# A change to a kernel

A Trainium2 kernel in raw Bass. Each change is traced through the code before it is run; then its result is given, and at the end why.

## The inputs

From the reference program:

~~~python
kernel_name = 'mk_dlrm_tower_d1_rec_r8_62ba59'
~~~

The reference program's inputs, by name, type and shape:

~~~text
dense_ctx: float32 [512, 16]
ids: int32 [512, 32]
tbl_0: float32 [1250, 16]
tbl_1: float32 [125000, 16]
tbl_2: float32 [125000, 16]
tbl_3: float32 [1000, 16]
tbl_4: float32 [1000, 16]
tbl_5: float32 [12500, 16]
tbl_6: float32 [12500, 16]
tbl_7: float32 [1250, 16]
tbl_8: float32 [12500, 16]
tbl_9: float32 [12500, 16]
tbl_10: float32 [12500, 16]
tbl_11: float32 [12500, 16]
tbl_12: float32 [12500, 16]
tbl_13: float32 [125000, 16]
tbl_14: float32 [12500, 16]
tbl_15: float32 [1250, 16]
tbl_16: float32 [125000, 16]
tbl_17: float32 [12500, 16]
tbl_18: float32 [1250, 16]
tbl_19: float32 [1250, 16]
tbl_20: float32 [1000, 16]
tbl_21: float32 [125000, 16]
tbl_22: float32 [125000, 16]
tbl_23: float32 [12500, 16]
tbl_24: float32 [1000, 16]
tbl_25: float32 [1250, 16]
tbl_26: float32 [1000, 16]
tbl_27: float32 [12500, 16]
tbl_28: float32 [1250, 16]
tbl_29: float32 [1000, 16]
tbl_30: float32 [1250, 16]
tbl_31: float32 [12500, 16]
W_top1: float32 [208, 512]
b_top1: float32 [512]
W_top2: float32 [512, 256]
b_top2: float32 [256]
W_top3: float32 [256, 1]
L0_rec_W0: float32 [32, 32, 64]
L0_rec_W1: float32 [32, 64, 64]
L0_rec_W2: float32 [32, 64, 64]
~~~

## The kernel

This version passes the check below.

~~~python
from contextlib import ExitStack
import numpy as np
import concourse.bass as bass
from concourse import mybir
F32 = mybir.dt.float32
BF16 = mybir.dt.bfloat16
I32 = mybir.dt.int32
ALU = mybir.AluOpType
ACT = mybir.ActivationFunctionType
AX_X = mybir.AxisListType.X
B, M, D, H = 512, 32, 16, 64
P = 128
NT = B // P
CH = 512
DC = CH // P
PAIR = 2 * CH
NPAIR = D * P // PAIR
OUT1, OUT2, NCTX = 512, 256, 16
T1 = 5
T2 = M * H // P
PARTS = 3
DMA_TILES = (3, 4, 5, 6, 7, 8, 9, 10, 11, 12, 13, 14, 15)
KEPT_TILES = tuple(t for t in range(T2) if t not in DMA_TILES)
ORDER2 = (3, 4, 5, 0, 6, 7, 8, 1, 9, 10, 11, 2, 12, 13, 14, 15)
ORDER3 = DMA_TILES + KEPT_TILES
POOL_TILES = {("L2", 0): (5, 8, 11), ("L3", 0): (5, 8, 11, 14, 0),
              ("L2", 1): (5, 8, 11), ("L3", 1): (5, 8, 11, 14, 0)}
DVE_SLOTS = 6
POOL_SLOTS = 4
BC_SLOTS = 3
GATHERS_FIRST = 16
TURN_AT, HI_AT, REST_AT, MID_AT, LO_AT, KEEP_AT = 3, 4, 7, 8, 9, 9
AHEAD = (13, 14, 15)
SUM3_AT = 4
def fill_order():
    order = []
    for j in range(2):
        order += [("bc", j, t) for t in ORDER2 if t in KEPT_TILES]
        order += [("rep", j + 1, 0)] + [("shift", j + 1, t) for t in range(T1)]
    return order + [("none", 2, 0)] * (-len(order) % BC_SLOTS)
FILLS = fill_order()
REAL_FILLS = [x for x in FILLS if x[0] != "none"]
FIRST_FILLS = 1 + T1
COPIES = [x for x in FILLS if x[0] in ("bc", "rep")]
PRODUCTS = [(layer, j, t) for j in range(2) for layer, order in (("L2", ORDER2), ("L3", ORDER3)) for t in order]
DVE_PRODUCTS = [x for x in PRODUCTS if x[2] not in POOL_TILES[x[:2]]]
POOL_PRODUCTS = [x for x in PRODUCTS if x[2] in POOL_TILES[x[:2]]]
assert len(AHEAD) == BC_SLOTS
assert len(DVE_PRODUCTS) % DVE_SLOTS == 0 and len(POOL_PRODUCTS) % POOL_SLOTS == 0
assert all(("L2", j, ORDER2[-1]) in DVE_PRODUCTS and ("L3", j, ORDER3[-1]) in DVE_PRODUCTS for j in range(2))
assert all(x in DVE_PRODUCTS for x in PRODUCTS if x[0] == "L2" and x[2] in KEPT_TILES)
def interaction_tower(nc, ids, tables, sel, ident, w0a, w0b, w1, w2, ctx_t,
                      wt1, bt1, wt2, bt2, wt3, x_dram, out):
    with ExitStack() as ctx:
        def sb(name, shape, dt=F32):
            return ctx.enter_context(nc.sbuf_tensor(name, shape, dt))
        def sem(name):
            return ctx.enter_context(nc.semaphore(name))
        idx = sb("idx", [P, M], I32)
        emb = sb("emb", [P, M, D])
        sel_sb = sb("sel_sb", [PARTS * M, sel.shape[1]], BF16)
        id_sb = sb("id_sb", [P, P])
        x_hi = sb("x_hi", [P, CH], BF16)
        x_mid = sb("x_mid", [P, CH], BF16)
        x_lo = sb("x_lo", [P, CH], BF16)
        x_rest = sb("x_rest", [P, CH])
        xp = sb("xp", [PARTS * M, 2, PAIR], BF16)
        x_rep = sb("x_rep", [P, PAIR])
        x_all = sb("x_all", [P, CH])
        x_bc = sb("x_bc", [P, T2, PAIR])
        xk1 = sb("xk1", [P, PAIR])
        xk2 = sb("xk2", [P, PAIR])
        z1 = sb("z1", [P, T1, PAIR])
        z = sb("z", [P, DVE_SLOTS, PAIR])
        zp = sb("zp", [P, POOL_SLOTS, PAIR])
        relu = sb("relu", [P, 2, CH])
        sums = sb("sums", [P, 2, 3, B])
        w0_sb = sb("w0_sb", [P, T1, H])
        w0b_sb = sb("w0b_sb", [P, T1 - 1, H])
        w1_sb = sb("w1_sb", [P, T2, H])
        w2_sb = sb("w2_sb", [P, T2, H])
        wt1a_sb = sb("wt1a_sb", [P, OUT1])
        wt1b_sb = sb("wt1b_sb", [H + NCTX, OUT1])
        wt2_sb = sb("wt2_sb", [P, OUT1 // P, OUT2])
        wt3_sb = sb("wt3_sb", [P, OUT2 // P])
        bt1_sb = sb("bt1_sb", [P, OUT1 // P])
        bt2_sb = sb("bt2_sb", [P, OUT2 // P])
        h_a = sb("h_a", [P, B])
        h_b = sb("h_b", [H + NCTX, B])
        h1 = x_bc[:, 0:2, :].rearrange("p a (c b) -> p (a c) b", b=B)
        h2 = x_bc[:, 2, :].rearrange("p (c b) -> p c b", b=B)
        upper = x_bc[0:H, 3:5, :].rearrange("p a (c b) -> p (a c) b", b=B)[:, 0:3, :]
        y_sb = x_bc[0:1, 5, 0:B]
        acc = ctx.enter_context(nc.psum_tensor("acc", [P, 2, CH], F32))
        bc = ctx.enter_context(nc.psum_tensor("bc", [P, BC_SLOTS, PAIR], F32))
        s_idx = sem("idx_loaded")
        s_go = sem("gathers_may_start")
        s_gathered = sem("rows_gathered")
        s_const = sem("x_constants_loaded")
        s_w = sem("layer_weights_loaded")
        s_wt = sem("tower_weights_loaded")
        s_w0 = sem("w0_folded")
        s_turned = sem("rows_turned")
        s_hi = sem("hi_split")
        s_rest = sem("rest_left")
        s_mid = sem("mid_split")
        s_lo = sem("lo_split")
        s_xp = [sem(f"parts_in_place_{j}") for j in range(2)]
        s_fill = sem("psum_filled")
        s_copy = sem("replica_copied")
        s_all = sem("x_all_ready")
        s_dram = sem("x_in_dram")
        s_xd = {t: sem(f"replica_{t}_loaded") for t in DMA_TILES}
        s_z1 = sem("layer1_products")
        s_z = sem("products_by_vector")
        s_zp = sem("products_by_gpsimd")
        s_used = sem("vector_products_used")
        s_zp_used = sem("gpsimd_products_used")
        s_layer1 = sem("layer1_accumulated")
        s_xk = {n: sem(f"xk{n}_ready") for n in (1, 2)}
        s_relu = {n: sem(f"relu{n}_ready") for n in (1, 2, 3)}
        s_sum = sem("dims_summed")
        s_fold = sem("pairs_folded")
        s_upper = sem("upper_moved")
        s_h = sem("tower_input_ready")
        s_m1 = sem("tower1_accumulated")
        s_h1 = sem("tower1_ready")
        s_m2 = sem("tower2_accumulated")
        s_h2 = sem("tower2_ready")
        s_m3 = sem("tower3_accumulated")
        s_y = sem("y_ready")
        s_out = sem("out_written")
        block = ctx.enter_context(nc.Block())
        def filled(r, kind, j, t=0):
            return FIRST_FILLS + r * len(REAL_FILLS) + REAL_FILLS.index((kind, j, t)) + 1
        def copied(r, kind, j, t=0):
            return 1 + r * len(COPIES) + COPIES.index((kind, j, t)) + 1
        def product(r, layer, j, t):
            return r * len(DVE_PRODUCTS) + DVE_PRODUCTS.index((layer, j, t)) + 1
        def pool_product(r, layer, j, t):
            return r * len(POOL_PRODUCTS) + POOL_PRODUCTS.index((layer, j, t)) + 1
        def product1(r, j, t):
            return T1 * (2 * r + j) + t + 1
        def parts(r, j):
            return 16 * 2 * PARTS * (r + 1 + j // 2)
        def used(r, layer, j, t):
            return DVE_SLOTS + product(r, layer, j, t)
        def pair(r, j):
            return 2 * r + j + 1
        def fill_slot(kind, j, t=0):
            return FILLS.index((kind, j, t)) % BC_SLOTS
        def product_slot(layer, j, t):
            return DVE_PRODUCTS.index((layer, j, t)) % DVE_SLOTS
        def pool_slot(layer, j, t):
            return POOL_PRODUCTS.index((layer, j, t)) % POOL_SLOTS
        def wait_replica(eng, r, layer, j, t):
            if t in DMA_TILES:
                eng.wait_ge(s_xd[t], 16 * 2 * pair(r, j))
            else:
                eng.wait_ge(s_copy, copied(r, "bc", j, t))
        def rows_of(t):
            return P if t < T1 - 1 else M
        @block.sync
        def _(sp):
            def load_indices(tile):
                sp.dma_start(idx[:], ids.rearrange("(t p) f -> t p f", p=P)[tile]).then_inc(s_idx, 16)
            def place_parts(j, chunks=(0, 1)):
                for c in chunks:
                    for n, part in enumerate((x_hi, x_mid, x_lo)):
                        q = (2 * j + c) * M
                        sp.dma_start(xp[n * M:(n + 1) * M, j, c * CH:(c + 1) * CH],
                                     part[q:q + M, :]).then_inc(s_xp[j], 16)
            load_indices(0)
            sp.dma_start(sel_sb[:], sel).then_inc(s_const, 16)
            sp.dma_start(id_sb[:], ident).then_inc(s_const, 16)
            sp.dma_start(w0_sb[:, 0:T1 - 1, :], w0a[:, 0:T1 - 1, :]).then_inc(s_w, 16)
            sp.dma_start(w0_sb[0:M, T1 - 1, :], w0a[0:M, T1 - 1, :]).then_inc(s_w, 16)
            sp.dma_start(w0b_sb[:], w0b).then_inc(s_w, 16)
            sp.dma_start(w1_sb[:], w1.rearrange("m h k -> (m h) k").rearrange("(t p) k -> p t k", p=P)
                         ).then_inc(s_w, 16)
            sp.dma_start(w2_sb[:], w2.rearrange("m h k -> (m h) k").rearrange("(t p) k -> p t k", p=P)
                         ).then_inc(s_w, 16)
            sp.dma_start(wt1a_sb[:], wt1[0:P, :]).then_inc(s_wt, 16)
            sp.dma_start(wt1b_sb[:], wt1[P:P + H + NCTX, :]).then_inc(s_wt, 16)
            sp.dma_start(wt2_sb[:], wt2.rearrange("(t p) n -> p t n", p=P)).then_inc(s_wt, 16)
            sp.dma_start(wt3_sb[:], wt3).then_inc(s_wt, 16)
            sp.dma_start(bt1_sb[:], bt1).then_inc(s_wt, 16)
            sp.dma_start(bt2_sb[:], bt2).then_inc(s_wt, 16)
            sp.dma_start(h_b[H:H + NCTX, :], ctx_t).then_inc(s_wt, 16)
            def store_x(tile):
                sp.wait_ge(s_all, tile + 1)
                for c in range(2 * PAIR // CH):
                    sp.dma_start(x_dram[tile, :, c * CH:(c + 1) * CH], x_all[c * M:(c + 1) * M, :]
                                 ).then_inc(s_dram, 16)
            def load_replicas(tile, j, t):
                for q in range(2):
                    row = x_dram[tile, 2 * t + q:2 * t + q + 1, j * PAIR:(j + 1) * PAIR]
                    sp.dma_start(x_bc[q * H:(q + 1) * H, t, :], row.to_broadcast([H, PAIR])
                                 ).then_inc(s_xd[t], 16)
            def next_replicas(r, j, tile):
                for t in DMA_TILES:
                    if ("L3", j, t) in DVE_PRODUCTS:
                        sp.wait_ge(s_z, product(r, "L3", j, t))
                    else:
                        sp.wait_ge(s_zp, pool_product(r, "L3", j, t))
                    load_replicas(tile, 1 - j, t)
            sp.wait_ge(s_gathered, 16 * M)
            load_indices(1)
            sp.wait_ge(s_lo, 1)
            place_parts(0)
            store_x(0)
            sp.wait_ge(s_dram, 16 * 4)
            for t in DMA_TILES:
                load_replicas(0, 0, t)
            place_parts(1)
            def round_(r, load, more):
                if more:
                    sp.wait_ge(s_gathered, 16 * M * (r + 2))
                if load:
                    load_indices(r + 2)
                next_replicas(r, 0, r)
                if not more:
                    return
                sp.wait_ge(s_lo, r + 2)
                sp.wait_ge(s_fill, filled(r, "bc", 0, KEPT_TILES[-1]))
                place_parts(0)
                store_x(r + 1)
                sp.wait_ge(s_fill, filled(r, "bc", 1, KEPT_TILES[-1]))
                place_parts(1, (0,))
                sp.wait_ge(s_dram, 16 * 4 * (r + 2))
                place_parts(1, (1,))
                next_replicas(r, 1, r + 1)
            with sp.Fori(0, NT - 2) as r:
                round_(r, True, True)
            round_(NT - 2, False, True)
            round_(NT - 1, False, False)
            sp.wait_ge(s_y, 1)
            sp.dma_start(out.rearrange("b n -> n b"), y_sb).then_inc(s_out, 16)
            sp.wait_ge(s_out, 16)
        @block.gpsimd
        def _(pool):
            def gather(first, last):
                for f in range(first, last):
                    nc.gpsimd.indirect_dma_start(
                        emb[:, f, :], None, tables[f],
                        bass.IndirectOffsetOnAxis(idx[:, f:f + 1], axis=0)).then_inc(s_gathered, 16)
            def multiply(r, layer, j):
                xk, s_ready = (xk1, s_xk[1]) if layer == "L2" else (xk2, s_xk[2])
                pool.wait_ge(s_ready, 4 * pair(r, j))
                for which, _, t in [x for x in POOL_PRODUCTS if x[:2] == (layer, j)]:
                    wait_replica(pool, r, layer, j, t)
                    pool.wait_ge(s_zp_used, pool_product(r, layer, j, t))
                    nc.gpsimd.tensor_tensor(zp[:, pool_slot(layer, j, t), :], x_bc[:, t, :], xk[:],
                                            ALU.mult).then_inc(s_zp, 1)
            def start_gather(tile):
                pool.wait_ge(s_turned, tile)
                pool.wait_ge(s_idx, 16 * (tile + 1))
                nc.gpsimd.sem_inc(s_go, 1)
                gather(0, GATHERS_FIRST)
            def round_(r, rest, more):
                multiply(r, "L2", 0)
                if rest:
                    gather(GATHERS_FIRST, M)
                multiply(r, "L3", 0)
                multiply(r, "L2", 1)
                if more:
                    start_gather(r + 2)
                multiply(r, "L3", 1)
            pool.wait_ge(s_idx, 16)
            gather(0, M)
            start_gather(1)
            with pool.Fori(0, NT - 2) as r:
                round_(r, True, True)
            round_(NT - 2, True, False)
            round_(NT - 1, False, False)
        @block.scalar
        def _(act):
            def copy_bc(r, j, t):
                act.wait_ge(s_z, product(r, "L2", j, t))
                nc.scalar.activation(x_bc[:, t, :], bc[:, fill_slot("bc", j, t), :], ACT.Copy).then_inc(s_copy, 1)
            def copy_rep(r, j):
                act.wait_ge(s_fill, filled(r, "rep", j))
                nc.scalar.activation(x_rep[:], bc[:, fill_slot("rep", j), :], ACT.Copy).then_inc(s_copy, 1)
            def split_hi(n):
                act.wait_ge(s_turned, n)
                nc.scalar.activation(x_hi[:], acc[:, 0, :], ACT.Copy).then_inc(s_hi, 1)
            def keep_x(n):
                act.wait_ge(s_rest, n)
                nc.scalar.activation(x_all[:], acc[:, 0, :], ACT.Copy).then_inc(s_all, 1)
            def split_mid(n):
                act.wait_ge(s_rest, n)
                nc.scalar.activation(x_mid[:], x_rest[:], ACT.Copy).then_inc(s_mid, 1)
            def evacuate(layer, at):
                if layer < 3:
                    xk = (xk1, xk2)[layer - 1]
                    for c in range(2):
                        for half in range(2):
                            nc.scalar.activation(xk[half * H:(half + 1) * H, c * CH:(c + 1) * CH],
                                                 acc[c * H:(c + 1) * H, at, :], ACT.Relu).then_inc(s_xk[layer], 1)
                nc.scalar.activation(relu[:, at, :], acc[:, at, :], ACT.Relu).then_inc(s_relu[layer], 1)
            def pass_(r, j, more, turn):
                for n, t in enumerate(ORDER2):
                    if t in KEPT_TILES:
                        copy_bc(r, j, t)
                    if turn and n == HI_AT:
                        split_hi(r + 2)
                    if turn and n == MID_AT:
                        split_mid(r + 2)
                    if turn and n == KEEP_AT:
                        act.wait_ge(s_dram, 16 * 4 * (r + 1))
                        keep_x(r + 2)
                if more:
                    copy_rep(r, j + 1)
                act.wait_ge(s_used, used(r, "L2", j, ORDER2[-1]))
                evacuate(2, j)
                if more:
                    act.wait_ge(s_layer1, pair(r, j + 1))
                    evacuate(1, 1 - j)
                act.wait_ge(s_used, used(r, "L3", j, ORDER3[-1]))
                evacuate(3, j)
            split_hi(1)
            split_mid(1)
            keep_x(1)
            copy_rep(-1, 2)
            act.wait_ge(s_layer1, 1)
            evacuate(1, 0)
            with act.Fori(0, NT - 1) as r:
                pass_(r, 0, True, False)
                pass_(r, 1, True, True)
            pass_(NT - 1, 0, True, False)
            pass_(NT - 1, 1, False, False)
            act.wait_ge(s_fold, 1)
            nc.scalar.activation(upper, sums[H:P, 0, :, :], ACT.Copy).then_inc(s_upper, 1)
            act.wait_ge(s_wt, 16 * 7)
            for n in range(OUT1 // P):
                act.wait_ge(s_m1, n + 1)
                nc.scalar.activation(h1[:, n, :], bc[:, n // 2, (n % 2) * B:(n % 2 + 1) * B], ACT.Relu,
                                     bias=bt1_sb[:, n:n + 1]).then_inc(s_h1, 1)
            for n in range(OUT2 // P):
                act.wait_ge(s_m2, n + 1)
                nc.scalar.activation(h2[:, n, :], bc[:, 2, n * B:(n + 1) * B], ACT.Relu,
                                     bias=bt2_sb[:, n:n + 1]).then_inc(s_h2, 1)
            act.wait_ge(s_m3, 1)
            nc.scalar.activation(y_sb, acc[0:1, 0, :], ACT.Copy).then_inc(s_y, 1)
        @block.vector
        def _(dve):
            def subtract_hi(n):
                dve.wait_ge(s_hi, n)
                nc.vector.tensor_tensor(x_rest[:], acc[:, 0, :], x_hi[:], ALU.subtract).then_inc(s_rest, 1)
            def split_lo(n):
                dve.wait_ge(s_mid, n)
                nc.vector.tensor_tensor(x_lo[:], x_rest[:], x_mid[:], ALU.subtract).then_inc(s_lo, 1)
            def sum_dims(layer, n, j, tile):
                dve.wait_ge(s_relu[layer], n)
                nc.vector.tensor_reduce(sums[:, j, layer - 1, bass.ts(tile, P)],
                                        relu[:, j, :].rearrange("p (d b) -> p b d", b=P),
                                        AX_X, ALU.add).then_inc(s_sum, 1)
            def multiply1(t, n_fill, slot):
                rows = rows_of(t)
                dve.wait_ge(s_fill, n_fill)
                nc.vector.tensor_tensor(z1[0:rows, t, :], bc[0:rows, slot, :], x_rep[0:rows, :],
                                        ALU.mult).then_inc(s_z1, 1)
            def multiply(r, layer, j, t):
                dve.wait_ge(s_used, product(r, layer, j, t))
                out_z = z[:, product_slot(layer, j, t), :]
                if layer == "L2" and t in KEPT_TILES:
                    dve.wait_ge(s_fill, filled(r, "bc", j, t))
                    x = bc[:, fill_slot("bc", j, t), :]
                else:
                    wait_replica(dve, r, layer, j, t)
                    x = x_bc[:, t, :]
                nc.vector.tensor_tensor(out_z, x, (xk1 if layer == "L2" else xk2)[:], ALU.mult).then_inc(s_z, 1)
            def layer2(r, j, steps, turn=False):
                if 0 in steps:
                    dve.wait_ge(s_xk[1], 4 * pair(r, j))
                for n in steps:
                    if ("L2", j, ORDER2[n]) in DVE_PRODUCTS:
                        multiply(r, "L2", j, ORDER2[n])
                    if turn and n == REST_AT:
                        subtract_hi(r + 2)
                    if turn and n == LO_AT:
                        split_lo(r + 2)
            def layers1_and_3(r, j, more):
                if more:
                    dve.wait_ge(s_copy, copied(r, "rep", j + 1))
                    for t in range(T1):
                        multiply1(t, filled(r, "shift", j + 1, t), fill_slot("shift", j + 1, t))
                dve.wait_ge(s_xk[2], 4 * pair(r, j))
                for n, t in enumerate(ORDER3):
                    if ("L3", j, t) in DVE_PRODUCTS:
                        multiply(r, "L3", j, t)
                    if n == 1:
                        sum_dims(2, pair(r, j), j, r)
                    if more and n == 4:
                        sum_dims(1, pair(r, j + 1), 1 - j, r if j == 0 else r + 1)
            def round_(r, more):
                layer2(r, 0, range(SUM3_AT + 1, T2))
                layers1_and_3(r, 0, True)
                layer2(r, 1, range(SUM3_AT + 1))
                sum_dims(3, pair(r, 0), 0, r)
                layer2(r, 1, range(SUM3_AT + 1, T2), more)
                layers1_and_3(r, 1, more)
                if more:
                    layer2(r + 1, 0, range(SUM3_AT + 1))
                sum_dims(3, pair(r, 1), 1, r)
            dve.wait_ge(s_w, 16 * 5)
            for q, rows, t in ((M, M, 0), (2 * M, 2 * M, 0), (0, M, 1)):
                w, wb = w0_sb[q:q + rows, t:T1 - 1, :], w0b_sb[q:q + rows, t:, :]
                nc.vector.tensor_tensor(w, w, wb, ALU.add).then_inc(s_w0, 1)
            subtract_hi(1)
            split_lo(1)
            dve.wait_ge(s_copy, 1)
            for t in range(T1):
                multiply1(t, filled(-1, "shift", 2, t), fill_slot("shift", 2, t))
            layer2(0, 0, range(SUM3_AT + 1))
            sum_dims(1, 1, 0, 0)
            with dve.Fori(0, NT - 1) as r:
                round_(r, True)
            round_(NT - 1, False)
            dve.wait_ge(s_sum, 6 * NT)
            nc.vector.tensor_tensor(sums[:, 0, :, :], sums[:, 0, :, :], sums[:, 1, :, :],
                                    ALU.add).then_inc(s_fold, 1)
            dve.wait_ge(s_fold, 1)
            dve.wait_ge(s_upper, 1)
            for n, dst in enumerate((h_a[0:H, :], h_a[H:P, :], h_b[0:H, :])):
                nc.vector.tensor_tensor(dst, sums[0:H, 0, n, :], upper[:, n, :], ALU.add).then_inc(s_h, 1)
        @block.tensor
        def _(pe):
            def turn(tile):
                pe.wait_ge(s_gathered, 16 * M * (tile + 1))
                for dd, c in np.ndindex(DC, D // DC):
                    d = c * DC + dd
                    mm = nc.tensor.matmul(acc[c * M:(c + 1) * M, 0, dd * P:(dd + 1) * P], emb[:, :, d],
                                          id_sb[:], start=True, stop=True)
                mm.then_inc(s_turned, 1)
            def replicate(slot, kind, j, t):
                n = {"rep": 0, "shift": 1 + t, "bc": 1 + T1 + t}[kind]
                for c in range(2):
                    mm = nc.tensor.matmul(bc[:, slot, c * CH:(c + 1) * CH], sel_sb[:, n * P:(n + 1) * P],
                                          xp[:, j % 2, c * CH:(c + 1) * CH], start=True, stop=True)
                mm.then_inc(s_fill, 1)
            def fill(r, n):
                if FILLS[n % len(FILLS)][0] == "none":
                    return
                kind, j, t = FILLS[n - BC_SLOTS]
                if kind in ("bc", "rep"):
                    pe.wait_ge(s_copy, copied(r, kind, j, t))
                if kind == "shift":
                    pe.wait_ge(s_z1, product1(r, j, t))
                kind, j, t = FILLS[n % len(FILLS)]
                if kind == "rep":
                    pe.wait_ge(s_xp[j % 2], parts(r, j))
                replicate(n % BC_SLOTS, kind, j, t)
            def fill_after(r, kind, j, t, more):
                n = FILLS.index((kind, j, t)) + BC_SLOTS
                if more or n < FILLS.index(("rep", 2, 0)):
                    fill(r, n)
            def accumulate(zt, w, at, first, last):
                for c in range(2):
                    mm = nc.tensor.matmul(acc[c * H:(c + 1) * H, at, :], w, zt[:, c * CH:(c + 1) * CH],
                                          start=first, stop=last)
                return mm
            def layer23(r, layer, j, t, n):
                w = (w1_sb if layer == "L2" else w2_sb)[:, t, :]
                if (layer, j, t) in DVE_PRODUCTS:
                    pe.wait_ge(s_z, product(r, layer, j, t))
                    zt, s_done = z[:, product_slot(layer, j, t), :], s_used
                else:
                    pe.wait_ge(s_zp, pool_product(r, layer, j, t))
                    zt, s_done = zp[:, pool_slot(layer, j, t), :], s_zp_used
                accumulate(zt, w, j, n == 0, n == T2 - 1).then_inc(s_done, 1)
            def layer1(r, j, more):
                fill_after(r, "rep", j, 0, more)
                for t in range(T1):
                    pe.wait_ge(s_z1, product1(r, j, t))
                    rows = rows_of(t)
                    mm = accumulate(z1[0:rows, t, :], w0_sb[0:rows, t, :], j % 2, t == 0, t == T1 - 1)
                    if t == T1 - 1:
                        mm.then_inc(s_layer1, 1)
                    fill_after(r, "shift", j, t, more)
                if j == 2:
                    for n, (kind, _, _) in enumerate(FILLS):
                        if kind == "none":
                            fill(r, n + BC_SLOTS)
            def pass_(r, j, more, with_turn):
                pe.wait_ge(s_relu[1], pair(r, j))
                for n, t in enumerate(ORDER2):
                    layer23(r, "L2", j, t, n)
                    if t in KEPT_TILES and FILLS[FILLS.index(("bc", j, t)) + BC_SLOTS][0] == "bc":
                        fill_after(r, "bc", j, t, more)
                    if n in AHEAD and (more or j == 0):
                        fill(r, FILLS.index(("rep", j + 1, 0)) + AHEAD.index(n))
                    if with_turn and n == TURN_AT:
                        pe.wait_ge(s_relu[3], pair(r, 0))
                        turn(r + 1)
                if j == 0:
                    layer1(r, 1, more)
                elif more:
                    pe.wait_ge(s_all, r + 2)
                    layer1(r, 2, more)
                pe.wait_ge(s_relu[2], pair(r, j))
                for n, t in enumerate(ORDER3):
                    layer23(r, "L3", j, t, n)
            pe.wait_ge(s_const, 16 * 2)
            turn(0)
            pe.wait_ge(s_xp[0], parts(-1, 2))
            for n, (kind, j, t) in enumerate(FILLS):
                if (kind, j) == ("rep", 2) or (kind, j) == ("shift", 2) and t < BC_SLOTS - 1:
                    mm = replicate(n % BC_SLOTS, kind, j, t)
            pe.wait_ge(s_w, 16 * 5)
            pe.wait_ge(s_w0, 3)
            nc.tensor.sem_inc(s_used, DVE_SLOTS)
            nc.tensor.sem_inc(s_zp_used, POOL_SLOTS)
            layer1(-1, 2, True)
            with pe.Fori(0, NT - 1) as r:
                pass_(r, 0, True, False)
                pass_(r, 1, True, True)
            pass_(NT - 1, 0, False, False)
            pass_(NT - 1, 1, False, False)
            pe.wait_ge(s_wt, 16 * 7)
            pe.wait_ge(s_h, 3)
            for n in range(OUT1 // P):
                dst = bc[:, n // 2, (n % 2) * B:(n % 2 + 1) * B]
                nc.tensor.matmul(dst, wt1a_sb[:, n * P:(n + 1) * P], h_a[:], start=True, stop=False)
                nc.tensor.matmul(dst, wt1b_sb[:, n * P:(n + 1) * P], h_b[:], start=False,
                                 stop=True).then_inc(s_m1, 1)
            for n in range(OUT2 // P):
                for c in range(OUT1 // P):
                    pe.wait_ge(s_h1, c + 1)
                    mm = nc.tensor.matmul(bc[:, 2, n * B:(n + 1) * B], wt2_sb[:, c, n * P:(n + 1) * P],
                                          h1[:, c, :], start=(c == 0), stop=(c == OUT1 // P - 1))
                mm.then_inc(s_m2, 1)
            for c in range(OUT2 // P):
                pe.wait_ge(s_h2, c + 1)
                mm = nc.tensor.matmul(acc[0:1, 0, :], wt3_sb[:, c:c + 1], h2[:, c, :],
                                      start=(c == 0), stop=(c == OUT2 // P - 1))
            mm.then_inc(s_m3, 1)
def selections():
    q = np.arange(P)
    rows = [q % M]
    rows += [(q % M + 4 * t + q // M) % M for t in range(T1)]
    rows += [2 * t + q // H for t in range(T2)]
    return np.concatenate([(np.arange(PARTS * M)[:, None] % M == r[None, :]) for r in rows], axis=1)
def kernel(**inputs):
    import ml_dtypes
    import concourse.bacc as bacc
    from concourse.bass_utils import run_bass_kernel_spmd
    nc = bacc.Bacc("TRN2", target_bir_lowering=False, num_devices=1)
    arrays = {}
    def give(name, a):
        a = np.ascontiguousarray(a)
        arrays[name] = a
        return nc.dram_tensor(name, a.shape, mybir.dt.from_np(a.dtype), kind="ExternalInput").ap()
    w0 = np.asarray(inputs["L0_rec_W0"])
    m = np.arange(M)
    shift = np.arange(M // 2 + 1)[:, None]
    direct = w0[m[None, :], (m[None, :] + shift) % M]
    mirror = w0[(m[None, :] + shift) % M, m[None, :]]
    tiled = [a[:16].reshape(4, P, H).transpose(1, 0, 2) for a in (direct, mirror)]
    last = direct[M // 2, np.arange(P) % M][:, None, :]
    args = [
        give("ids_dram", inputs["ids"]),
        [give(f"tbl_{f}_dram", inputs[f"tbl_{f}"]) for f in range(M)],
        give("sel_dram", selections().astype(ml_dtypes.bfloat16)),
        give("ident_dram", np.eye(P, dtype=np.float32)),
        give("w0a_dram", np.concatenate([tiled[0], last], axis=1)),
        give("w0b_dram", tiled[1]),
        give("w1_dram", inputs["L0_rec_W1"]),
        give("w2_dram", inputs["L0_rec_W2"]),
        give("ctx_dram", np.asarray(inputs["dense_ctx"]).T),
        give("wt1_dram", inputs["W_top1"]),
        give("bt1_dram", np.asarray(inputs["b_top1"]).reshape(OUT1 // P, P).T),
        give("wt2_dram", inputs["W_top2"]),
        give("bt2_dram", np.asarray(inputs["b_top2"]).reshape(OUT2 // P, P).T),
        give("wt3_dram", np.asarray(inputs["W_top3"]).reshape(OUT2 // P, P).T),
    ]
    out = nc.dram_tensor("out_dram", (B, 1), F32, kind="ExternalOutput").ap()
    x_dram = nc.dram_tensor("x_dram", (NT, M, 2 * PAIR), F32).ap()
    interaction_tower(nc, *args, x_dram, out)
    return run_bass_kernel_spmd(nc, [arrays], core_ids=[0]).results[0]["out_dram"]
~~~

## The check

Each version is built for the chip and then run in the instruction-level simulator with its race detector on. The run must end, and the outputs must be finite and agree with the reference within bounds. A version can fail by a data race, a semaphore race, a deadlock, NaN or inf, wrong values, a read of memory that it has not written, or a refusal by the build. The simulator fills memory that was never written with NaN and refuses most reads of bytes that still belong to an earlier tile.

## Change 1, to the kernel above

~~~diff
--- before.py
+++ after.py
@@ -31,6 +31,8 @@
 GATHERS_FIRST = 16
 TURN_AT, HI_AT, REST_AT, MID_AT, LO_AT, KEEP_AT = 3, 4, 7, 8, 9, 9
 AHEAD = (13, 14, 15)
+TOWER2_AT, TOWER3_AT = (4, 7), 11
+FOLD_AT, ADD_AT = 4, 8
 SUM3_AT = 4
 def fill_order():
     order = []
@@ -81,16 +83,17 @@
         w2_sb = sb("w2_sb", [P, T2, H])
         wt1a_sb = sb("wt1a_sb", [P, OUT1])
         wt1b_sb = sb("wt1b_sb", [H + NCTX, OUT1])
+        wt1c_sb = sb("wt1c_sb", [P, OUT1])
         wt2_sb = sb("wt2_sb", [P, OUT1 // P, OUT2])
         wt3_sb = sb("wt3_sb", [P, OUT2 // P])
         bt1_sb = sb("bt1_sb", [P, OUT1 // P])
         bt2_sb = sb("bt2_sb", [P, OUT2 // P])
         h_a = sb("h_a", [P, B])
         h_b = sb("h_b", [H + NCTX, B])
-        h1 = x_bc[:, 0:2, :].rearrange("p a (c b) -> p (a c) b", b=B)
-        h2 = x_bc[:, 2, :].rearrange("p (c b) -> p c b", b=B)
-        upper = x_bc[0:H, 3:5, :].rearrange("p a (c b) -> p (a c) b", b=B)[:, 0:3, :]
-        y_sb = x_bc[0:1, 5, 0:B]
+        h1 = z1[:, 0:2, :].rearrange("p a (c b) -> p (a c) b", b=B)
+        h2 = z1[:, 2, :].rearrange("p (c b) -> p c b", b=B)
+        upper = z1[0:H, 3:5, :].rearrange("p a (c b) -> p (a c) b", b=B)[:, 0:3, :]
+        y_sb = z1[0:1, 4, B:2 * B]
         acc = ctx.enter_context(nc.psum_tensor("acc", [P, 2, CH], F32))
         bc = ctx.enter_context(nc.psum_tensor("bc", [P, BC_SLOTS, PAIR], F32))
         s_idx = sem("idx_loaded")
@@ -147,6 +150,9 @@
             return DVE_SLOTS + product(r, layer, j, t)
         def pair(r, j):
             return 2 * r + j + 1
+        tower_parts = (slice(0, B - P), slice(B - P, B))
+        def tower1_psum(n):
+            return bc[:, n // 2, (n % 2) * B:(n % 2 + 1) * B]
         def fill_slot(kind, j, t=0):
             return FILLS.index((kind, j, t)) % BC_SLOTS
         def product_slot(layer, j, t):
@@ -182,6 +188,8 @@
                          ).then_inc(s_w, 16)
             sp.dma_start(wt1a_sb[:], wt1[0:P, :]).then_inc(s_wt, 16)
             sp.dma_start(wt1b_sb[:], wt1[P:P + H + NCTX, :]).then_inc(s_wt, 16)
+            for q in range(2):
+                sp.dma_start(wt1c_sb[q * H:(q + 1) * H, :], wt1[P:P + H, :]).then_inc(s_wt, 16)
             sp.dma_start(wt2_sb[:], wt2.rearrange("(t p) n -> p t n", p=P)).then_inc(s_wt, 16)
             sp.dma_start(wt3_sb[:], wt3).then_inc(s_wt, 16)
             sp.dma_start(bt1_sb[:], bt1).then_inc(s_wt, 16)
@@ -234,7 +242,7 @@
                 round_(r, True, True)
             round_(NT - 2, False, True)
             round_(NT - 1, False, False)
-            sp.wait_ge(s_y, 1)
+            sp.wait_ge(s_y, 2)
             sp.dma_start(out.rearrange("b n -> n b"), y_sb).then_inc(s_out, 16)
             sp.wait_ge(s_out, 16)
         @block.gpsimd
@@ -298,10 +306,30 @@
                             nc.scalar.activation(xk[half * H:(half + 1) * H, c * CH:(c + 1) * CH],
                                                  acc[c * H:(c + 1) * H, at, :], ACT.Relu).then_inc(s_xk[layer], 1)
                 nc.scalar.activation(relu[:, at, :], acc[:, at, :], ACT.Relu).then_inc(s_relu[layer], 1)
-            def pass_(r, j, more, turn):
+            def move_upper(part):
+                act.wait_ge(s_fold, part + 1)
+                cols = tower_parts[part]
+                nc.scalar.activation(upper[:, :, cols], sums[H:P, 0, :, cols], ACT.Copy).then_inc(s_upper, 1)
+            def tower1(part):
+                cols = tower_parts[part]
+                for n in range(OUT1 // P):
+                    act.wait_ge(s_m1, (OUT1 // P) * part + n + 1)
+                    nc.scalar.activation(h1[:, n, cols], tower1_psum(n)[:, cols], ACT.Relu,
+                                         bias=bt1_sb[:, n:n + 1]).then_inc(s_h1, 1)
+            def tower2_and_3(part):
+                cols = tower_parts[part]
+                for n in range(OUT2 // P):
+                    act.wait_ge(s_m2, (OUT2 // P) * part + n + 1)
+                    nc.scalar.activation(h2[:, n, cols], bc[:, 2, n * B:(n + 1) * B][:, cols], ACT.Relu,
+                                         bias=bt2_sb[:, n:n + 1]).then_inc(s_h2, 1)
+                act.wait_ge(s_m3, part + 1)
+                nc.scalar.activation(y_sb[:, cols], acc[0:1, 0, cols], ACT.Copy).then_inc(s_y, 1)
+            def pass_(r, j, more, turn, last=False):
                 for n, t in enumerate(ORDER2):
                     if t in KEPT_TILES:
                         copy_bc(r, j, t)
+                    if last and n == 7:
+                        move_upper(0)
                     if turn and n == HI_AT:
                         split_hi(r + 2)
                     if turn and n == MID_AT:
@@ -316,6 +344,11 @@
                 if more:
                     act.wait_ge(s_layer1, pair(r, j + 1))
                     evacuate(1, 1 - j)
+                if last:
+                    act.wait_ge(s_wt, 16 * 9)
+                    tower1(0)
+                    move_upper(1)
+                    tower2_and_3(0)
                 act.wait_ge(s_used, used(r, "L3", j, ORDER3[-1]))
                 evacuate(3, j)
             split_hi(1)
@@ -328,20 +361,9 @@
                 pass_(r, 0, True, False)
                 pass_(r, 1, True, True)
             pass_(NT - 1, 0, True, False)
-            pass_(NT - 1, 1, False, False)
-            act.wait_ge(s_fold, 1)
-            nc.scalar.activation(upper, sums[H:P, 0, :, :], ACT.Copy).then_inc(s_upper, 1)
-            act.wait_ge(s_wt, 16 * 7)
-            for n in range(OUT1 // P):
-                act.wait_ge(s_m1, n + 1)
-                nc.scalar.activation(h1[:, n, :], bc[:, n // 2, (n % 2) * B:(n % 2 + 1) * B], ACT.Relu,
-                                     bias=bt1_sb[:, n:n + 1]).then_inc(s_h1, 1)
-            for n in range(OUT2 // P):
-                act.wait_ge(s_m2, n + 1)
-                nc.scalar.activation(h2[:, n, :], bc[:, 2, n * B:(n + 1) * B], ACT.Relu,
-                                     bias=bt2_sb[:, n:n + 1]).then_inc(s_h2, 1)
-            act.wait_ge(s_m3, 1)
-            nc.scalar.activation(y_sb, acc[0:1, 0, :], ACT.Copy).then_inc(s_y, 1)
+            pass_(NT - 1, 1, False, False, True)
+            tower1(1)
+            tower2_and_3(1)
         @block.vector
         def _(dve):
             def subtract_hi(n):
@@ -370,6 +392,17 @@
                     wait_replica(dve, r, layer, j, t)
                     x = x_bc[:, t, :]
                 nc.vector.tensor_tensor(out_z, x, (xk1 if layer == "L2" else xk2)[:], ALU.mult).then_inc(s_z, 1)
+            def fold_pairs(part):
+                dve.wait_ge(s_sum, 6 * (NT - 1) + (1 if part == 0 else 5 - 1))
+                cols, layers = tower_parts[part], slice(0, 3 - part)
+                nc.vector.tensor_tensor(sums[:, 0, layers, cols], sums[:, 0, layers, cols],
+                                        sums[:, 1, layers, cols], ALU.add).then_inc(s_fold, 1)
+            def add_chunks(part):
+                dve.wait_ge(s_upper, part + 1)
+                dve.wait_ge(s_fold, part + 1)
+                cols = tower_parts[part]
+                for n, dst in enumerate((h_a[0:H, cols], h_a[H:P, cols], h_b[0:H, cols])):
+                    nc.vector.tensor_tensor(dst, sums[0:H, 0, n, cols], upper[:, n, cols], ALU.add).then_inc(s_h, 1)
             def layer2(r, j, steps, turn=False):
                 if 0 in steps:
                     dve.wait_ge(s_xk[1], 4 * pair(r, j))
@@ -393,12 +426,20 @@
                         sum_dims(2, pair(r, j), j, r)
                     if more and n == 4:
                         sum_dims(1, pair(r, j + 1), 1 - j, r if j == 0 else r + 1)
+                    if not more and n == FOLD_AT:
+                        fold_pairs(1)
+                    if not more and n == ADD_AT:
+                        add_chunks(1)
             def round_(r, more):
                 layer2(r, 0, range(SUM3_AT + 1, T2))
                 layers1_and_3(r, 0, True)
+                if not more:
+                    fold_pairs(0)
                 layer2(r, 1, range(SUM3_AT + 1))
                 sum_dims(3, pair(r, 0), 0, r)
                 layer2(r, 1, range(SUM3_AT + 1, T2), more)
+                if not more:
+                    add_chunks(0)
                 layers1_and_3(r, 1, more)
                 if more:
                     layer2(r + 1, 0, range(SUM3_AT + 1))
@@ -417,13 +458,6 @@
             with dve.Fori(0, NT - 1) as r:
                 round_(r, True)
             round_(NT - 1, False)
-            dve.wait_ge(s_sum, 6 * NT)
-            nc.vector.tensor_tensor(sums[:, 0, :, :], sums[:, 0, :, :], sums[:, 1, :, :],
-                                    ALU.add).then_inc(s_fold, 1)
-            dve.wait_ge(s_fold, 1)
-            dve.wait_ge(s_upper, 1)
-            for n, dst in enumerate((h_a[0:H, :], h_a[H:P, :], h_b[0:H, :])):
-                nc.vector.tensor_tensor(dst, sums[0:H, 0, n, :], upper[:, n, :], ALU.add).then_inc(s_h, 1)
         @block.tensor
         def _(pe):
             def turn(tile):
@@ -482,7 +516,37 @@
                     for n, (kind, _, _) in enumerate(FILLS):
                         if kind == "none":
                             fill(r, n + BC_SLOTS)
-            def pass_(r, j, more, with_turn):
+            def tower1(part):
+                cols = tower_parts[part]
+                pe.wait_ge(s_h, 3 * (part + 1))
+                for n in range(OUT1 // P):
+                    dst = tower1_psum(n)[:, cols]
+                    nc.tensor.matmul(dst, wt1a_sb[:, n * P:(n + 1) * P], h_a[:, cols], start=True, stop=False)
+                    mm = nc.tensor.matmul(dst, wt1b_sb[:, n * P:(n + 1) * P], h_b[:, cols], start=False,
+                                          stop=(part == 0))
+                    if part == 0:
+                        mm.then_inc(s_m1, 1)
+            def tower1_last_pair():
+                cols = tower_parts[1]
+                pe.wait_ge(s_sum, 6 * NT)
+                for n in range(OUT1 // P):
+                    nc.tensor.matmul(tower1_psum(n)[:, cols], wt1c_sb[:, n * P:(n + 1) * P], sums[:, 1, 2, cols],
+                                     start=False, stop=True).then_inc(s_m1, 1)
+            def tower2(part, n):
+                cols = tower_parts[part]
+                for c in range(OUT1 // P):
+                    pe.wait_ge(s_h1, (OUT1 // P) * part + c + 1)
+                    mm = nc.tensor.matmul(bc[:, 2, n * B:(n + 1) * B][:, cols], wt2_sb[:, c, n * P:(n + 1) * P],
+                                          h1[:, c, cols], start=(c == 0), stop=(c == OUT1 // P - 1))
+                mm.then_inc(s_m2, 1)
+            def tower3(part):
+                cols = tower_parts[part]
+                for c in range(OUT2 // P):
+                    pe.wait_ge(s_h2, (OUT2 // P) * part + c + 1)
+                    mm = nc.tensor.matmul(acc[0:1, 0, cols], wt3_sb[:, c:c + 1], h2[:, c, cols],
+                                          start=(c == 0), stop=(c == OUT2 // P - 1))
+                mm.then_inc(s_m3, 1)
+            def pass_(r, j, more, with_turn, last=False):
                 pe.wait_ge(s_relu[1], pair(r, j))
                 for n, t in enumerate(ORDER2):
                     layer23(r, "L2", j, t, n)
@@ -498,9 +562,17 @@
                 elif more:
                     pe.wait_ge(s_all, r + 2)
                     layer1(r, 2, more)
+                if last:
+                    pe.wait_ge(s_wt, 16 * 9)
+                    pe.wait_ge(s_copy, copied(r, "bc", j, KEPT_TILES[-1]))
+                    tower1(0)
                 pe.wait_ge(s_relu[2], pair(r, j))
                 for n, t in enumerate(ORDER3):
                     layer23(r, "L3", j, t, n)
+                    if last and n in TOWER2_AT:
+                        tower2(0, TOWER2_AT.index(n))
+                    if last and n == TOWER3_AT:
+                        tower3(0)
             pe.wait_ge(s_const, 16 * 2)
             turn(0)
             pe.wait_ge(s_xp[0], parts(-1, 2))
@@ -516,25 +588,12 @@
                 pass_(r, 0, True, False)
                 pass_(r, 1, True, True)
             pass_(NT - 1, 0, False, False)
-            pass_(NT - 1, 1, False, False)
-            pe.wait_ge(s_wt, 16 * 7)
-            pe.wait_ge(s_h, 3)
-            for n in range(OUT1 // P):
-                dst = bc[:, n // 2, (n % 2) * B:(n % 2 + 1) * B]
-                nc.tensor.matmul(dst, wt1a_sb[:, n * P:(n + 1) * P], h_a[:], start=True, stop=False)
-                nc.tensor.matmul(dst, wt1b_sb[:, n * P:(n + 1) * P], h_b[:], start=False,
-                                 stop=True).then_inc(s_m1, 1)
+            pass_(NT - 1, 1, False, False, True)
+            tower1(1)
+            tower1_last_pair()
             for n in range(OUT2 // P):
-                for c in range(OUT1 // P):
-                    pe.wait_ge(s_h1, c + 1)
-                    mm = nc.tensor.matmul(bc[:, 2, n * B:(n + 1) * B], wt2_sb[:, c, n * P:(n + 1) * P],
-                                          h1[:, c, :], start=(c == 0), stop=(c == OUT1 // P - 1))
-                mm.then_inc(s_m2, 1)
-            for c in range(OUT2 // P):
-                pe.wait_ge(s_h2, c + 1)
-                mm = nc.tensor.matmul(acc[0:1, 0, :], wt3_sb[:, c:c + 1], h2[:, c, :],
-                                      start=(c == 0), stop=(c == OUT2 // P - 1))
-            mm.then_inc(s_m3, 1)
+                tower2(1, n)
+            tower3(1)
 def selections():
     q = np.arange(P)
     rows = [q % M]
~~~

### Trace

1. The diff in order.
- Constants `TOWER2_AT`, `TOWER3_AT`, `FOLD_AT`, `ADD_AT`.
- New SBUF `wt1c_sb`, [128, 512] fp32. `h1`, `h2`, `upper`, `y_sb` become views of `z1` instead of `x_bc`.
- Helpers `tower_parts` (columns 0:384 and 384:512) and `tower1_psum`.
- Sync: two more loads on `s_wt`; `s_y` awaited at 2.
- Scalar: `move_upper`, `tower1`, `tower2_and_3`, used inside the last pass and after it.
- Vector: `fold_pairs` and `add_chunks`, in the last round; the tail with `wait_ge(s_sum, 6 * NT)` removed.
- Tensor: tower parts interleaved in the last pass; new `tower1_last_pair` adding `wt1c_sb` times `sums[:, 1, 2, cols]`.

2. Space and constants. The large buffers in KiB per partition are x_bc 64, z 24, z1 20, zp 16, sums 12, xk1 and xk2 8, w1 and w2 8, wt1a/b/c 6, sel about 5.5, and roughly 32 for the rest. The total is near 196, against about 208 usable. `s_wt` receives wt1a, wt1b, wt1c twice, wt2, wt3, bt1, bt2 and ctx: 9 DMAs, matching `16 * 9`. Both halves of `wt1c_sb` are written before use.

3. Are the `z1` views free when written? The last layer-1 products are made in `layers1_and_3(3, 0, True)` and read by PE `layer1(3, 1)`, which ends in the `s_layer1` increment. ACT waits `s_layer1` for `pair(3, 1)` = 8 in `pass_(3, 0, True)`, before the last pass and `move_upper(0)`. The four views use z1 rows 0:2, 2, 3:5 and the end of row 4. `upper` takes chunks 0..2 of rows 3 and 4, that is columns up to 512 of row 4, and `y_sb` starts at B = 512. No overlap.

4. Is `bc` free for tower 1? FILLS holds 18 entries. COPIES holds 8, so `copied(3, "bc", 1, 2)` = 1 + 24 + 6 + 1 = 32. ACT makes 1 + 24 + 4 + 3 = 32 copies in all, so the wait is reachable. Each `copy_bc` follows DVE's read through `s_z`. With `more` False, fills stop below index 12, so nothing refills slots. Each `tower1_psum(n)` is one 2 KiB bank; ACT reads bank n only after `s_m1` n+1 while PE writes the next one. This closes.

5. Accumulation flags. The Trainium skill (PSUM) says a first matmul clears the written-bits of the whole bank in its quadrants. `tower1(1)` opens each bank once, and `tower1_last_pair` then adds with `start=False`; no other start hits that bank between. Part 0's data in the same bank was already read: PE passed `s_h1` at 4 in `tower2(0, 0)`. `tower3(0)` writes acc bank 0 while the L3 group runs in bank 1. Bank 0's last reader is `evacuate(3, 0)`, earlier on ACT than the `s_h2` increments that PE awaits.

6. Can the interleaving hang? PE's `tower1(0)` needs `s_h` 3, from `add_chunks(0)` after DVE's L2 products. That needs `move_upper(0)`, issued by ACT after n = 7 on `s_fold` 1, which DVE raised before `layer2(3, 1, ...)`. ACT's `tower1(0)` gets `s_m1` 1..4 before PE waits `s_relu[2]`, and `evacuate(2, 1)` comes earlier on ACT. `move_upper(1)` needs `s_fold` 2 at DVE's n = 4. DVE then reaches n = 8 and needs `s_upper` 2. PE at n = 4 needs only `s_h1` 4. No cycle is found.

7. `s_sum` by hand. Before the loop, `sum_dims(1, 1, 0, 0)` gives 1. Each of rounds 0, 1, 2 adds six (layer 2 j0, layer 1 j1, layer 3 j0, layer 2 j1, layer 1 of the next tile, layer 3 j1), giving 7, 13, 19. `fold_pairs(0)` waits 6·3 + 1 = 19, which covers every sum of tiles 0..2. Correct.

8. Round 3 continues: layer 2 j0 is 20, layer 1 j1 is 21, layer 3 j0 is 22, layer 2 j1 is 23, layer 3 j1 is 24. The total 24 equals `6 * NT`. What does `fold_pairs(1)` need? It takes `layers = slice(0, 2)` and columns 384:512, reading `sums[:, 0, 0:2, cols]` and `sums[:, 1, 0:2, cols]`. The element `sums[:, 1, 1, 384:512]` is written by `sum_dims(2, pair(3, 1), 1, 3)`, increment 23. The wait is `6 * (NT - 1) + (5 - 1)` = 22, met before that reduce finishes.

9. Does another wait on DVE cover increment 23? The reduce is issued at n == 1 of ORDER3. Then come n = 2 (t = 5, a Pool product), n = 3 (t = 6) and n = 4 (t = 7), then the fold. The two multiplies wait `s_used` at `product(...)`. With 6 initial credits this certifies products six back, all issued before the reduce. Their `s_xd` waits certify replica loads started after the previous pair's products. The fold itself waits only `s_sum` at 22. No semaphore path leads from the reduce's completion to the fold.

10. Does DVE queue order suffice? The Trainium skill (VectorE: DVE Perf Modes) states that the DRAIN does not make a same-engine read-after-write safe and that a semaphore is needed. It also measured that one intervening DVE op removes the stale read; here two multiplies stand between. That may keep values right on silicon, but it is no semaphore edge for a race detector. The removed tail waited the full `6 * NT` on the same engine, and the following add waited on `s_fold`, so own-engine ordering was carried by semaphores.

11. Remaining reads. Chunk 2 of part 1 takes layer 3 j0, increment 22, covered. The last-pair matmul waits 24 for layer 3 j1. `add_chunks(1)` waits `s_fold` and `s_upper` at 2. Output waits `s_y` 2. All close.

12. Weighing. The single fault is the read of `sums[:, 1, 1, 384:512]` by `fold_pairs(1)` under a wait one short, 22 against 23. It is unordered by any semaphore on every schedule, so a race report should be met first. Wrong values are less likely, since the reduce is issued well ahead. A pass would require the detector to accept DVE program order as completion order.

Verdict before the run: it fails with a data race (chance of passing: 6 in 100).

### Result

The version failed with a data race.

~~~text
RaceCondition: Single-core race (core 0)
READ(sums) without proper synchronization with prior op WRITE(sums) which is DVE instruction #261, but this READ is only synchronized with DVE instructions through #255.
Prior Instruction I-1945 : DVE TensorReduce wait:S[relu2_ready]>=8 out=[dt.float32@sums_set+2432:[[3072, 128], [1, 128]]] in=[dt.float32@relu_set+512:[[1024, 128], [1, 128], [128, 4]]] op=AluOpType.add axis=AxisListType.X  update:S[dims_summed]++1
Current Instruction I-1953 : DVE TensorTensor wait:S[dims_summed]>=22 out=[dt.float32@sums_set+384:[[3072, 128], [512, 2], [1, 128]]] in=[dt.float32@sums_set+384:[[3072, 128], [512, 2], [1, 128]], dt.float32@sums_set+1920:[[3072, 128], [512, 2], [1, 128]]] op=AluOpType.add  update:S[pairs_folded]++1
~~~

## Trying a fix

Steps 8 and 9 found this. The WRITE, instruction #261 with `relu2_ready>=8`, is `sum_dims(2, 8, 1, 3)`, increment 23; the READ is `fold_pairs(1)`, waiting `dims_summed>=22`. Its second input, from `sums_set+1920`, includes `sums[:, 1, 1, 384:512]`. The wait must count 23.

~~~diff
--- before.py
+++ after.py
@@ -394,5 +394,5 @@
                 nc.vector.tensor_tensor(out_z, x, (xk1 if layer == "L2" else xk2)[:], ALU.mult).then_inc(s_z, 1)
             def fold_pairs(part):
-                dve.wait_ge(s_sum, 6 * (NT - 1) + (1 if part == 0 else 5 - 1))
+                dve.wait_ge(s_sum, 6 * (NT - 1) + (1 if part == 0 else 5))
                 cols, layers = tower_parts[part], slice(0, 3 - part)
                 nc.vector.tensor_tensor(sums[:, 0, layers, cols], sums[:, 0, layers, cols],
~~~

The wait becomes 18 + 5 = 23, so the layer 2 reduce of pair 1 is complete before the fold reads it. Increment 23 is issued at n = 1, ahead of the fold at n = 4, and its `s_relu[2]` comes from `evacuate(2, 1)`, which awaits nothing from the fold, so no deadlock follows. Part 0 keeps 19. Increment 24 comes after the fold. The remaining risk is a race in the later tower parts that the stop hid. Chance of passing: 92 in 100.

The patched version passed the check.

The patched version passed, so a wait of 23 orders the fold after the reduce, and no later fault appeared in the simulator; the patched version was not run on a chip. The patch cures the fault and adds no more order than needed: increment 24 still comes after the fold, part 0 keeps 19, and the change's overlap stays.

## Why change 1 failed

The deciding rule is that issue order on DVE does not count as completion: between the write and the read there must be an explicit drain or a semaphore wait, direct or through a chain of waits, that can pass only once the write has completed. A wait at 22 can pass before the reduce that makes increment 23 has completed, and no other wait before the fold covers that reduce. The Trainium skill (VectorE: DVE Perf Modes) agrees that DRAIN does not make a same-engine read-after-write safe. Before the change, the tail's `dve.wait_ge(s_sum, 6 * NT)` protected the fold. The message's synchronization through #255 likely comes from `dve.wait_ge(s_xk[2], 4 * pair(r, j))`, which vouches for the last layer-2 product.

On a chip (not run), harm is unlikely: the same page measured that one intervening DVE op removes the stale read, and the multiplies for tiles 6 and 7 stand between.

The trace in hindsight. The forecast of a data race was right. Steps 8 and 9 decided it, and both hold. The result settles step 12's doubt about whether the detector takes DVE program order as completion: it does not. The patched version, which differs only in the wait, also bears out steps 3 to 6: the `z1` views, the `bc` banks, the accumulation flags and the interleaving raised no fault in the simulator.

To carry over. When a final full-count wait is split into partial waits inside interleaved work, number every increment of the shared semaphore in issue order and compare each wait with the increment of the last write the instruction reads, even when both run on the same VectorE queue. A smaller count is enough only where another wait or an explicit drain already orders that write before the read.
